# A change to a kernel

A Trainium2 kernel in Tile. Each change is traced through the code before it is run; then its result is given, and at the end why.

## The inputs

From the reference program:

~~~python
kernel_name = 'mk_metaformer_d2_conv_nchw256_4e8ece'
~~~

The reference program's inputs, by name, type and shape:

~~~text
x: float32 [2, 256, 64, 64]
L0_conv_w_qk: float32 [512, 256]
L0_conv_qk_g: float32 [512]
L0_conv_qk_b: float32 [512]
L0_conv_qk_m: float32 [512]
L0_conv_qk_v: float32 [512]
L0_conv_w_v: float32 [256, 256]
L0_conv_v_g: float32 [256]
L0_conv_v_b: float32 [256]
L0_conv_v_m: float32 [256]
L0_conv_v_v: float32 [256]
L0_conv_w_pe: float32 [256, 1, 5, 5]
L0_conv_pe_g: float32 [256]
L0_conv_pe_b: float32 [256]
L0_conv_pe_m: float32 [256]
L0_conv_pe_v: float32 [256]
L0_conv_w_proj: float32 [256, 256]
L0_conv_pr_g: float32 [256]
L0_conv_pr_b: float32 [256]
L0_conv_pr_m: float32 [256]
L0_conv_pr_v: float32 [256]
L0_ffn_U_i: float32 [256, 256]
L0_ffn_V_i: float32 [256, 256]
L0_ffn_b_i: float32 [256]
L0_ffn_U_f: float32 [256, 256]
L0_ffn_V_f: float32 [256, 256]
L0_ffn_b_f: float32 [256]
L0_ffn_U_c: float32 [256, 256]
L0_ffn_V_c: float32 [256, 256]
L0_ffn_b_c: float32 [256]
L0_ffn_U_o: float32 [256, 256]
L0_ffn_V_o: float32 [256, 256]
L0_ffn_b_o: float32 [256]
L1_conv_w_hw: float32 [32, 1, 3, 3]
L1_conv_b_hw: float32 [32]
L1_conv_w_w: float32 [32, 1, 1, 11]
L1_conv_b_w: float32 [32]
L1_conv_w_h: float32 [32, 1, 11, 1]
L1_conv_b_h: float32 [32]
L1_conv_ln_g: float32 [32]
L1_conv_ln_b: float32 [32]
L1_conv_in_proj_w: float32 [128, 32]
L1_conv_conv1d_w: float32 [64, 1, 4]
L1_conv_conv1d_b: float32 [64]
L1_conv_x_proj_w: float32 [34, 64]
L1_conv_dt_proj_w: float32 [64, 2]
L1_conv_dt_proj_b: float32 [64]
L1_conv_A_log: float32 [64, 16]
L1_conv_D: float32 [64]
L1_conv_out_proj_w: float32 [32, 64]
L1_ffn_gate_w: float32 [256, 8]
L1_ffn_gate_b: float32 [8]
L1_ffn_W1: float32 [8, 256, 512]
L1_ffn_b1: float32 [8, 512]
L1_ffn_W2: float32 [8, 512, 256]
L1_ffn_b2: float32 [8, 256]
~~~

## The kernel

This version passes the check below. Parts that the changes do not touch are left out, as marked.

~~~python
from contextlib import ExitStack
import numpy as np
import concourse.bass as bass
import concourse.tile as tile
from concourse import mybir
from concourse.bass import ds
from concourse.masks import make_identity
F32 = mybir.dt.float32
BF16 = mybir.dt.bfloat16
I32 = mybir.dt.int32
AF = mybir.ActivationFunctionType
ALU = mybir.AluOpType
AX = mybir.AxisListType
PSUM = bass.MemoryType.PSUM
P = 128
B, C, HH, WW = 2, 256, 64, 64
N = HH * WW
HEADS, HD, AREA = 8, 32, 4
NA = N // AREA
AROWS = HH // AREA
CH = 64
STEPS = N // CH
WARM = 14
# ... lines 24 to 26 left out
E, HID = 8, 512
TB, RB = 512, 256
# ... lines 29 to 38 left out
def window(d, size, lo=0, hi=None):
    hi = size if hi is None else hi
    return max(0, -(lo + d)), min(size, hi - lo - d)
class Shared:
    def __init__(self, tc, ctx, ap):
        nc = tc.nc
        cp = ctx.enter_context(tc.tile_pool(name="shared", bufs=1))
# ... lines 46 to 58 left out
        at = COL[name].start + i
# ... lines 60 to 70 left out
def area_attention(tc, sh, ap):
    nc, x = tc.nc, sh.x
    NM, NQ, GH = NA // P, NA // 512, HEADS // 2
    AREAS = [(b, a) for b in range(B) for a in range(AREA)]
    FULL, HALVES = slice(0, NA), [slice(512 * h, 512 * h + 512) for h in range(NQ)]
    with ExitStack() as ctx:
        cp = ctx.enter_context(tc.tile_pool(name="a_const", bufs=1))
        p1 = ctx.enter_context(tc.tile_pool(name="a_1", bufs=1))
# ... lines 79 to 81 left out
        ps2 = ctx.enter_context(tc.tile_pool(name="a_psum_2", bufs=1, space=PSUM))
        ctx.enter_context(tc.manual_schedule())
        for i, (b, a) in enumerate(AREAS):
# ... lines 85 to 88 left out
        for name in ("wq", "wk", "wv", "wpr"):
# ... lines 90 to 92 left out
        ones = cp.tile([P, HD], F32, name="ones")
        nc.gpsimd.memset(ones, 1.0)
# ... lines 95 to 98 left out
        held, xns, vhs, vts, qs, ks, kds, mxs, accs, ys, nms = ({} for _ in range(11))
        GROUPS = [(A, c) for A in range(len(AREAS)) for c in range(2)]
        HM = NM // NQ
# ... lines 102 to 107 left out
        def wide():
            return ps1.tile([P, 2, 512], F32, name="ps", tag="ps")
        def bank():
            return ps2.tile([P, 512], F32, name="po", tag="po")
        def temp(name, A):
            if (name, A) not in held:
                if early[0] is not None and A == 0:
# ... lines 115 to 118 left out
        def columns_of(half, part):
            return HALVES[half] if part is None else slice(512 * half + 256 * part, 512 * half + 256 * part + 256)
# ... lines 121 to 125 left out
        def area(A):
            b, a = AREAS[A]
            return x[:, :, b, a * NA : (a + 1) * NA]
        def average(src, to, half, more=None):
            ps = bank()
            for c in range(len(src)):
                nc.tensor.matmul(
                    ps, sh.mean_w, src[c][:, HALVES[half]], start=c == 0, stop=c == len(src) - 1
                )
            if more is None:
                nc.scalar.copy(to[:, HALVES[half]], ps)
            else:
                nc.scalar.activation(to[:, HALVES[half]], ps, AF.Identity, bias=more)
        def mean(A, half):
            average([area(A)[:, c] for c in range(2)], temp("pm", A), half)
        def mean_sum(A):
            mark(nc.vector.tensor_tensor(temp("pm", A), area(A)[:, 0], area(A)[:, 1], ALU.add))
# ... lines 143 to 148 left out
        def centre(A, c, at=FULL):
            if A not in xns:
                xns[A] = p1.tile([P, 2, NA], F32, name="xn")
            mark(nc.vector.tensor_tensor(xns[A][:, c, at], area(A)[:, c, at], temp("pm", A)[:, at], ALU.subtract))
        def square(A, c, at=FULL):
# ... lines 154 to 156 left out
        def root(A, part, at=FULL):
            n = (at.stop - at.start) // 32
            if part == 0:
# ... lines 160 to 163 left out
            elif part == 3:
                y = held.pop(("root", at.start))
# ... lines 166 to 169 left out
            else:
                cut = slice((part - 1) * n // 2, part * n // 2)
                y, t = held["root", at.start][:, cut], held["turned", at.start][:, cut]
                nc.gpsimd.tensor_tensor(y, t, minus_half.to_broadcast([P, n // 2]), ALU.pow)
        def scale(A, c, at=FULL):
# ... lines 175 to 177 left out
        def v_half(A, c, half):
            if A not in vhs:
                vhs[A] = p2.tile([P, 2, AROWS + 4, WW], F32, name="vh")
            ps, r0 = bank(), 2 + half * AROWS // NQ
            project(w["wv"], c, columns(xns[A]), HALVES[half], ps)
# ... lines 183 to 189 left out
        def v_tokens(A, c, half):
            blocks = bank().rearrange("p (m d) -> p m d", d=P)
            src = vhs[A][:, c, 2 : 2 + AROWS].rearrange("p r w -> p (r w)")
            if half == 0:
                vts[A, c] = p2.tile([P, NM, P], F32, name="vt")
# ... lines 195 to 198 left out
        def rows_of(wt, G, half, s, t, out, ps, part):
            A, c = GROUPS[G]
            ps = bank() if ps is None else ps
            at = columns_of(half, part)
# ... lines 203 to 205 left out
        def query(G, half, part=None, ps=None):
            if not part:
                if half == 0:
                    nms[G] = p2.tile([P, NQ, GH, NM], F32, name="nm")
                qs[G, half] = p2.tile([P, 512], F32, name=f"q{half}")
            rows_of(w["wq"], G, half, s_qk, t_qk, qs[G, half], ps, part)
        def key(G, half, ps=None):
# ... lines 213 to 220 left out
        CHUNKS += [(i, n) for i in range(HM, NM) for n in range(NQ)]
        def maxima(G, at):
            i, n = CHUNKS[at] if G == 0 else divmod(at, 2)
            keys = ks[G, n] if G == 0 else ks[G, 0] if n else kds[G]
            tiles, made = [wide(), wide()], []
            for h in range(GH):
                made.append(nc.tensor.matmul(
# ... lines 228 to 239 left out
            else:
                for h in range(GH):
# ... lines 242 to 246 left out
            return made[1].ins
        def join(G, half, eng=nc.gpsimd):
            nm = nms[G][:, :, :, HM * half : HM * half + HM]
            rest = p1.tile([P, GH, HM], F32, name="rest")
            parts = held["parts"] = p1.tile([P, GH, 3, HM], BF16, name="parts")
            least = nm[:, 0]
            if G == 0:
                nc.vector.tensor_tensor(rest, nm[:, 0], nm[:, 1], ALU.min)
                least = rest
            for i in range(2):
# ... lines 257 to 265 stand in the diff
            rows = p1.tile([n, P], BF16, name="rows")
            nc.scalar.copy(rows, ps)
            mxs[G, half] = p1.tile([P, 512], BF16, name=f"mx{half}")
            for h in range(GH):
                nc.sync.dma_start(
                    mxs[G, half][HD * h : HD * h + 3].rearrange("k (i n) -> k i n", n=P),
                    rows[3 * HM * h : 3 * HM * (h + 1)],
                )
        def taps(A):
            vh, a = vhs[A], AREAS[A][1]
            for lower in range(2):
                for c in range(2):
# ... lines 278 to 283 left out
                    for k in range(25):
# ... lines 285 to 289 left out
                        part = accs[A, c][:, r0:r1, w0:w1]
                        mark(nc.vector.scalar_tensor_tensor(
                            part, vh[:, c, 2 + r0 + dy : 2 + r1 + dy, w0 + dx : w1 + dx],
                            w_pe[:, c, k : k + 1], part, ALU.mult, ALU.add,
                        ))
                        yield
# ... lines 296 to 304 stand in the diff
            to = area(A)[:, co]
            nc.scalar.activation(to, to, AF.Identity, bias=t_pr[:, co : co + 1])
        def scores(G, n, m):
            tiles, k = [wide(), wide()], ks[G, m // HM]
            for h in range(GH):
                at = slice(HD * h, HD * h + 3)
# ... lines 311 to 314 left out
            for h in range(GH):
# ... lines 316 to 319 left out
            exs = []
            for i in range(2):
                exs.append(pe.tile([P, 2, 512], F32, name=f"{'ex' if m % 4 else 'sx'}{i}", bufs=2))
                nc.scalar.activation(exs[i], tiles[i], AF.Exp, scale=HD**-0.5)
            return exs
        values_of = [None]
        def on_columns(to, h, lhs, exs, first, last):
            nc.tensor.matmul(
                to[head(h)], lhs, exs[h // 2][:, h % 2], start=first, stop=last, tile_position=(0, HD * h)
            )
        def values(G, n, m, exs):
            A, c = GROUPS[G]
            if m == 0:
                values_of[0] = ps2.tile([P, 512], F32, name="av_o")
            for h in range(GH):
                on_columns(values_of[0], h, vts[A, c][:, m, head(h)], exs, m == 0, m == NM - 1)
            if m == NM - 1:
# ... lines 337 to 346 stand in the diff
            nc.vector.reciprocal(small, turned.rearrange("p (k i) -> p k i", i=32)[:, :, 0])
            nc.vector.transpose(
                total.rearrange("p (k i) -> p k i", i=32), small.unsqueeze(2).to_broadcast([P, 512 // 32, 32])
            )
            mark(nc.vector.tensor_tensor(y, y, total, ALU.mult))
        with ExitStack() as own:
# ... lines 353 to 359 left out
            s_pr, t_pr = fold("pr", 2)
# ... lines 361 to 377 left out
            first, second = (norm(at, half) for half, at in enumerate(HALVES))
            next(first)
            next(first)
# ... lines 381 to 383 left out
            for _ in first:
                pass
            query(0, 0, None, wide()[:, 0])
            key(0, 0, wide()[:, 0])
# ... lines 388 to 394 left out
            for _ in second:
# ... lines 396 to 398 left out
            key(0, 1, wide()[:, 0])
# ... lines 400 to 409 left out
            place(0, 0)
# ... lines 411 to 417 left out
        BEFORE = {2: [(0, place, 1)], 14: [(1, place, 0)]}
        BEFORE_AREA = [{4: [(1, square_sum)], 10: [(1, scale, 1)]}, {}]
        BEHIND = [
# ... lines 421 to 426 left out
        BEHIND_AREA = [
            {
                0: [(1, mean_of_sum, 1)], 1: [(-1, shift, 0)], 3: [(0, v_tokens, 0, 1)],
                4: [(1, variance_of_sum, 0)], 5: [(1, variance_of_sum, 1), (-1, shift, 1)], 6: [(0, v_tokens, 1, 0)],
                7: [(-1, output, 0, 0)], 8: [(-1, output, 1, 0, 0)], 9: [(-1, output, 0, 1)],
                12: [(-1, output, 1, 0, 1)], 14: [(0, v_tokens, 1, 1)],
            },
            {
                1: [(1, v_half, 0, 0)], 3: [(1, v_half, 1, 0), (2, mean_sum)], 5: [(-1, output, 1, 1)],
# ... lines 436 to 439 left out
        LATE = {11: [(1, join, 0)], 15: [(2, key_difference), (1, join, 1)]}
        LATE_AREA = [
            {
                1: [(1, centre, 0), (1, centre, 1)], 2: [(1, square, 0)], 3: [(1, square, 1)],
                4: [(-1, add_taps, 1)], 5: [(1, root, 0)], 6: [(1, root, 1)], 7: [(1, root, 2)],
                9: [(1, root, 3), (1, scale, 0)],
            },
            {15: [(0, add_taps, 0)]},
        ]
        BEFORE_FIRST = {0: [(1, query, 1)], 5: [(0, place, 1)], 14: [(1, place, 0)]}
        BEHIND_FIRST = {**BEHIND[0], 0: [(1, key, 1)], 1: []}
        BEHIND_AREA_FIRST = {**BEHIND_AREA[0], 0: []}
        LATE_FIRST = {0: [(1, key_difference)], 3: [(0, join, 1)], **LATE}
        AHEAD = {t: [(1, t)] for t in range(16)}
        order = [(0, 8 + i) for i in range(8)] + [(1, i) for i in range(16)]
        AHEAD_FIRST = dict(AHEAD)
        for t in range(16):
            AHEAD_FIRST[t] = [order.pop(0) for _ in range(2 if t < 8 else 1)]
        TAPS = [
# ... lines 459 to 464 stand in the diff
        ]
        def works(G, t, *tables):
            A, c = GROUPS[G]
            mine, around = tables
            plan = [(f, G + k, a, len(GROUPS)) for k, f, *a in mine.get(t, ())]
            plan += [(f, A + k, a, len(AREAS)) for k, f, *a in around.get(t, ())]
            for f, at, a, end in plan:
                if 0 <= at < end:
                    f(at, *a)
        at_end = mybir.DependencyInfo(mybir.DependencyClass.Sync, mybir.DependencyReason.DATA)
        pending, due, total = None, {}, None
        conv = iter(())
        for g in range(16 * len(GROUPS)):
            G, t = divmod(g, 16)
            A, c = GROUPS[G]
            n, m = divmod(t, NM)
# ... lines 481 to 494 stand in the diff
                    mm = maxima(G + k, at)
            if m == 0:
# ... lines 497 to 543 stand in the diff
    nc.vector.tensor_scalar(f, v, eps, None, ALU.add)
    nc.vector.tensor_scalar(a, f, -0.5, None, ALU.mult)
    nc.vector.tensor_scalar(i, f.bitcast(I32), 1, None, ALU.logical_shift_right)
    nc.vector.tensor_copy(f, i)
    nc.vector.tensor_scalar(f, f, -1.0, float(0x5F3759DF), ALU.mult, ALU.add)
    nc.vector.tensor_copy(i, f)
    y = i.bitcast(F32)
    yield y
    for _ in range(3):
# ... lines 553 to 557 left out
def three_parts(nc, pool, rest, name):
# ... lines 559 to 561 left out
    part = pool.tile(shape, BF16, name=f"{name}_part")
    for i in range(3):
        nc.vector.tensor_copy(part, rest)
        nc.vector.tensor_copy(parts[32 * i : 32 * i + 1], part[32 * i : 32 * i + 1])
        if i < 2:
            nc.vector.tensor_tensor(rest, rest, part, ALU.subtract)
    return parts
def recurrence(tc, sh, ap, mx, chunks):
    nc, x, tok = tc.nc, sh.x, sh.tok
    xn, xrows = mx.xn, mx.xrows
    M, K = B * CH, 4
    AFTER, EARLY = STEPS - 16, 4
    with ExitStack() as ctx:
        cp = ctx.enter_context(tc.tile_pool(name="r_const", bufs=1))
# ... lines 576 to 582 left out
        def halve():
            for k in range(2):
                for c in range(2):
                    nc.vector.tensor_scalar(v[:, k, c], v[:, k, c], 0.5, None, ALU.mult)
# ... lines 587 to 595 left out
        def normalise(tag, steps, again):
            with ExitStack() as own:
# ... lines 598 to 635 left out
                ready, last = measure(raw.pop(0)), None
                for g, j in enumerate(steps):
                    if g + 2 < len(steps):
                        raw[g + 2] = turn(steps[g + 2])
                    now, ready = ready, measure(raw.pop(g + 1)) if g + 1 < len(steps) else None
                    back = scale(*now)
                    if last is not None:
                        nc.scalar.copy(*last)
                    last = xs[:, :, j : j + K].rearrange("p c k m -> p c (k m)"), back.rearrange("p c k m -> p c (k m)")
                nc.scalar.copy(*last)
# ... lines 646 to 649 left out
        def run(pool, ps, m, xin, h, hc, houts, beside=None, ahead=None, kept=None, onward=None):
            late = len(houts) - (WARM if kept is not None else 0)
            def begin(j):
                banks = [ps.tile([P, 4, P], F32, name=f"z{c}") for c in range(2)]
                z = [[t[:, g, :m] for g in range(3)] for t in banks]
                if j >= late:
                    apart = beside.bank()
                    held = kept(j - late).rearrange("p c (g m) -> p c g m", g=3)
                    for c in range(2):
                        z[c][1] = apart[:, c, :m]
# ... lines 660 to 662 left out
                    nc.tensor.matmul(
                        apart[:, :, :m], sh.ident, held[:, :, 1], start=True, stop=False, skip_group_check=True
# ... lines 665 to 674 left out
            def gates(now, c, t=None, some=tuple(reversed(GATES))):
                t = pool.tile([P, 3, m], F32, name=f"t{c}") if t is None else t
                for g in some:
# ... lines 678 to 681 left out
            def next_cell(t, c):
                cell = pool.tile([P, m], F32, name=f"cell{c}")
                nc.vector.scalar_tensor_tensor(cell, t[:, 0], 1.0, t[:, 2], ALU.add, ALU.mult)
                if hc is not None:
# ... lines 686 to 694 left out
            def shift(a):
                return a.rearrange("p (b s) -> p b s", b=B)[:, :, : CH - 1]
            z, banks = begin(0)
            for j, out in enumerate(houts):
# ... lines 699 to 703 left out
                for c, g, k in order if h is not None else ():
# ... lines 705 to 708 left out
                turned = beside.turn(j - 1) if beside is not None and j else None
                if ahead is not None and ahead.main:
# ... lines 711 to 713 left out
                if ahead is not None and not ahead.main:
# ... lines 715 to 726 left out
                else:
                    parts = []
                    for c in range(2):
# ... lines 730 to 733 left out
                        if onward is None or j + 1 < len(houts):
                            two_states(out[:, c], hc_new[:, c], *parts[c])
                        else:
                            two_states(*(a[:, c, :, 1:] for a in onward[0]), *(shift(a) for a in parts[c]))
                    if onward is not None and j + 1 == len(houts):
                        for c in range(2):
                            two_states(*(a[:, c] for a in onward[1]), *parts[c])
                if turned is not None:
                    beside.add(j - 1, turned)
                    beside.tick(j > 56, j >= late)
                if ahead is not None:
                    ahead.after(j, here, banks)
                h, hc = out, hc_new
            if beside is not None:
                beside.add(len(houts) - 1, beside.turn(len(houts) - 1))
            return h, hc
        class Ahead:
            def __init__(self, xp, ps):
# ... lines 752 to 756 left out
                self.main, self.kept = False, {}
            def bank(self):
                return self.ps.tile([P, 2, C], F32, name="two", tag="two")
            def head(self, made):
                self.made = made
                self.pairs = [*range(STEPS - WARM, STEPS, 2), *range(AFTER, STEPS - WARM, 2)]
                dummy = made.tile([P, 1], F32, name="dummy")
                self.minus_half = made.tile([P, 1], F32, name="minus_half")
                nc.gpsimd.memset(self.minus_half, -0.5)
                nc.scalar.activation(dummy, sh.eps5, AF.Sqrt)
                self.take(0)
                self.measure(0)
                self.take(1)
                for i, eng, to in ((0, nc.vector, self.raw(-1)), (1, nc.gpsimd, self.raw(1))):
                    at = self.steps(i)
                    inv, less = self.inv[:, at], self.less[:, at]
                    if i == 1:
                        self.measure(1)
                    nc.scalar.activation(inv, self.mv[:, at, 1], AF.Sqrt, bias=sh.eps5)
                    nc.vector.reciprocal(inv, inv)
                    nc.vector.scalar_tensor_tensor(less, self.mv[:, at, 0], -1.0, inv, ALU.mult, ALU.mult)
                    self.head_scale(eng, i, to)
# ... lines 779 to 785 stand in the diff
                self.pool_root(self.steps(i))
                self.head_scale(nc.gpsimd, i, self.raw(i))
            def pool_root(self, at):
                inv, less = self.inv[:, at], self.less[:, at]
                nc.gpsimd.tensor_scalar(inv, self.mv[:, at, 1], 1e-5, None, ALU.add)
                nc.gpsimd.tensor_tensor(inv, inv, self.minus_half.to_broadcast([P, at.stop - at.start]), ALU.pow)
# ... lines 792 to 795 left out
            def take(self, i):
                self.turn_head(i)
                self.keep_head(i)
            def turn_head(self, i):
                self.taken = self.bank()
# ... lines 801 to 816 left out
            def head_back(self, i, xt):
                two = self.bank().rearrange("p a (b m) -> p a b m", b=2)
# ... lines 819 to 821 left out
            def back(self, j):
                if self.main:
# ... lines 824 to 829 left out
                for j0 in range(4 * (j - 1), 4 * j, 2) if 0 < j <= AFTER // 4 else ():
                    two = self.bank()
# ... lines 832 to 836 left out
            def turn_back(self, q):
                two = self.bank().rearrange("p c k -> p (c k)")[:, :C].rearrange("p (c m) -> p c m", c=2)
                back_step(two, self.xt.pop(q))
                self.back_at = q, two
            def keep_u(self, i, z):
                held = xs[:, 1, 4 + 6 * (i % 4) : 10 + 6 * (i % 4)].rearrange("p a m -> p (a m)")
                held = held.rearrange("p (c n) -> p c n", c=2)
                for c in range(2):
                    nc.scalar.copy(held[:, c], z[c][:, 0:3].rearrange("p g m -> p (g m)"))
                nc.sync.dma_start(mx.u_rows[i], held)
            def fetch_u(self, i):
                held = xs[:, :, 3 * i : 3 * i + 3].rearrange("p c a m -> p c (a m)")
# ... lines 849 to 854 stand in the diff
                    self.keep_u(j + 1, z)
                if self.main and 30 <= j < 30 + WARM:
                    self.fetch_u(j - 30)
                if not self.main and j + 2 < len(self.pairs):
                    self.keep_head(j + 2)
                    self.measure(j + 2)
                    self.head_root(j + 2)
                if not self.main:
                    self.measure_turned()
                if not self.main and j + 1 < len(self.pairs):
                    self.head_back(j + 1, self.raw(j + 1))
                if not self.main and j == 7:
                    mx.prepare(self.made, self.bank()[:, 0, : B * DI])
                if self.main and EARLY <= j + 2 < AFTER or not self.main and j >= WARM - EARLY:
                    q, two = self.back_at
                    nc.scalar.copy(xs[:, :, q], two)
                if self.main:
# ... lines 872 to 903 left out
        class Beside:
# ... lines 905 to 907 left out
            def bank(self):
                return self.ps.tile([P, 2, C], F32, name="two", tag="two")
            def turn(self, j):
                turned = self.bank()[:, 0]
# ... lines 912 to 914 left out
            def add(self, j, turned):
# ... lines 916 to 921 left out
                if j + 1 in self.ends:
                    by_pool = self.minus_half is not None and STEPS - WARM <= j < STEPS - 1
                    self.roots.append((self.pool_root if by_pool else self.root)(self.start, j + 1, self.mv))
                    self.start = j + 1
            def pool_root(self, j0, j1, mv):
                n, part = j1 - j0, slice(j0, j1)
# ... lines 928 to 930 left out
                nc.gpsimd.tensor_tensor(mx.less[:, part], mv[:, :n, 0], inv[:, :n], ALU.mult)
                nc.gpsimd.tensor_scalar(mx.less[:, part], mx.less[:, part], -1.0, None, ALU.mult)
                nc.gpsimd.tensor_scalar(mx.more[:, part], inv[:, :n], 1.0, None, ALU.add)
                self.norms += [(j0 + i, inv[:, i : i + 1]) for i in range(n)]
                yield
            def root(self, j0, j1, mv):
                n, part = j1 - j0, slice(j0, j1)
# ... lines 938 to 940 left out
                else:
                    y = self.pool.tile([P, n], F32, name="last")
# ... lines 943 to 946 left out
                nc.vector.scalar_tensor_tensor(mx.less[:, part], mv[:, :n, 0], -1.0, y, ALU.mult, ALU.mult)
                nc.vector.tensor_scalar(mx.more[:, part], y, 1.0, None, ALU.add)
                self.norms += [(j0 + i, inv[:, i : i + 1]) for i in range(n)]
                yield
            def norm(self):
                w, inv = self.norms.pop(0)
# ... lines 953 to 956 left out
            def add_norm(self, by_pool=False):
                w = self.left.pop(0)
# ... lines 959 to 963 left out
            def half_stats(self):
                while self.rest_of:
                    w = self.rest_of.pop(0)
                    nc.vector.bn_stats(mx.half[:, w, 0], tok[:, w, :P])
            def step(self):
                if self.roots and next(self.roots[0], self) is self:
                    self.roots.pop(0)
            def tick(self, fast=False, by_pool=False):
                if self.left:
                    self.add_norm(by_pool)
                for _ in range(1 + fast):
# ... lines 975 to 985 left out
        if chunks:
            made = ctx.enter_context(tc.tile_pool(name="r_made", bufs=1))
            mx.begin()
            sp = ctx.enter_context(tc.tile_pool(name="r_step", bufs=2))
# ... lines 990 to 993 left out
            first = cp.tile([P, 2, 2, M], F32, name="first")
            nc.gpsimd.memset(first, 0.0)
            ahead.head(made)
            guess, one = mx.guess, mx.one
            nc.gpsimd.memset(one, 1.0)
            tail = [xs[:, :, j] for j in range(STEPS - WARM, STEPS)]
            outs = [lambda: sp.tile([P, 2, M], F32, name="hw")] * WARM
            ways = (
                [first[:, i].rearrange("p c (b s) -> p c b s", b=B) for i in range(2)],
                [guess[:, i] for i in range(2)],
            )
            run(sp, ps, M, tail, None, None, outs, None, ahead, None, ways)
            ahead.main = True
# ... lines 1007 to 1010 left out
            h, hc = run(sp, ps, M, steps, first[:, 0], first[:, 1], steps, beside, ahead, ahead.kept.get)
            beside.rest()
            for i, t in enumerate((h, hc)):
                nc.vector.tensor_tensor(guess[:, i], guess[:, i], t, ALU.subtract)
            for b in range(B):
                last = slice(CH * (b + 1) - 1, CH * (b + 1))
                nc.gpsimd.memset(guess[:, :, :, last], 0.0)
            return beside.left
        mx.begin()
        with ExitStack() as own:
            made = own.enter_context(tc.tile_pool(name="r_made2", bufs=1))
            pc = own.enter_context(tc.tile_pool(name="r_psum_made", bufs=1, space=PSUM))
            own.enter_context(tc.manual_schedule())
            mx.prepare(made, pc.tile([P, 512], F32, name="made")[:, : B * DI])
            nc.gpsimd.memset(xn[:, :, 0:1], 0.0)
            nc.gpsimd.memset(xn[:, :, WW + 1 :], 0.0)
            halve()
        normalise("2", range(0, STEPS, K), True)
        load_tokens()
        with ExitStack() as own:
            wp = own.enter_context(tc.tile_pool(name="r_seq", bufs=1))
            sp = own.enter_context(tc.tile_pool(name="r_seq_step", bufs=2))
# ... lines 1033 to 1055 left out
def states_off(tc, guess, one, flag, ps):
# ... lines 1057 to 1065 left out
    total = ps.tile([P, 512], F32, name="total", tag="m")
    nc.tensor.matmul(total[0:1, 0:1], good, one[:, 0:1], start=True, stop=True)
    yield
    nc.vector.tensor_scalar(flag, total[0:1, 0:1], float(off.shape[1] * P), None, ALU.is_lt)
    yield
class Mixers:
    def __init__(self, tc, ctx, sh, ap, half, xrows):
# ... lines 1073 to 1075 left out
        cp = ctx.enter_context(tc.tile_pool(name="m_const", bufs=1))
# ... lines 1077 to 1085 left out
        self.half = half
# ... lines 1087 to 1097 left out
        self.ones = cp.tile([96, P], BF16, name="m_ones")
# ... lines 1099 to 1106 left out
        at = 4 * B * DI
# ... lines 1108 to 1114 left out
    def prepare(self, tp, both):
# ... lines 1116 to 1122 left out
        nc.tensor.matmul(both, *self.parts, start=True, stop=True)
        nc.vector.tensor_copy(self.w_dt, both)
# ... lines 1125 to 1133 left out
        nc.gpsimd.memset(self.ones, 1.0)
# ... lines 1135 to 1137 left out
    def add_norm(self, eng, w):
        part = self.sh.tok[:, w, :P]
        eng.tensor_scalar(part, part, self.more[:, w : w + 1], self.less[:, w : w + 1], ALU.mult, ALU.add)
    def convolutions(self, pool, ps):
        nc, xn, tok = self.tc.nc, self.xn, self.sh.tok
        def bank(name):
            return ps().tile([P, 512], F32, name=name, tag="m")
        def begin(at, n):
            pc = bank("pc").rearrange("p (c w) -> p c w", w=WW)[:, :n]
            bias = self.b_conv[:, at : at + n].unsqueeze(2).to_broadcast([96, n, WW])
            nc.tensor.matmul(pc, self.ones, bias, start=True, stop=False, skip_group_check=True)
# ... lines 1149 to 1170 left out
        def turn(at):
            pt = bank("pt").rearrange("p (i m) -> p i m", m=P)
# ... lines 1173 to 1198 left out
        bands = [at for at, _ in pieces if at is not None]
        ready = [fetch(*bands.pop(0))]
        for at, work in pieces:
            w = ready.pop(0) if at is not None else None
            if not ready and bands:
                ready.append(fetch(*bands.pop(0)))
# ... lines 1205 to 1208 left out
    def centre(self, pool, lo, hi, wide):
# ... lines 1210 to 1216 left out
        wide.tensor_tensor(halves, halves, m.unsqueeze(3).to_broadcast(all_), ALU.subtract)
        sq = pool.tile(all_, F32, name=f"c_sq{n}")
        if wide is nc.gpsimd:
            wide.tensor_tensor(sq, halves, halves, ALU.mult)
# ... lines 1221 to 1224 left out
        if wide is nc.gpsimd:
            nc.vector.tensor_scalar(v, v, 1.0 / GC, None, ALU.mult)
            *_, v = root_steps(nc, pool, v, few, 1e-5)
# ... lines 1228 to 1231 left out
        wide.tensor_tensor(halves, halves, v.unsqueeze(3).to_broadcast(all_), ALU.mult)
        yield
    def run(self, left, check=None):
# ... lines 1235 to 1238 left out
        with ExitStack() as ctx:
            p1 = ctx.enter_context(tc.tile_pool(name="m_1", bufs=1))
# ... lines 1241 to 1246 left out
            def bank(name):
                return psum[0].tile([P, 512], F32, name=name, tag="m")
            def temp(name):
                tag = "wm" if name == "rows" and temps[-1] is pt else name
# ... lines 1251 to 1254 left out
            def before_line(now, before):
                xl = now["xl"] = p2.tile([P, 4 + ML], F32, name="xl")
                if before is None:
# ... lines 1258 to 1261 left out
            def line(now, i):
                now["line"] = []
                for h in range(2):
                    part = bank("part")
                    now["line"].append(part)
                    for c in range(4):
                        at = CN * i + 4 * h + c
                        for half in range(2):
                            for b in range(B):
                                r = slice(64 * b, 64 * b + 64)
                                to = part[GC * b : GC * (b + 1), c * P : (c + 1) * P]
# ... lines 1273 to 1278 left out
            def line_out(now, apart):
                g, b_ = (sh.col(n, 0, 0, BC) for n in ("ln_g", "ln_b"))
                for h, part in enumerate(now.pop("line")):
                    for up in range(2):
                        to = now["xl"][BC * up : BC * (up + 1), 3 + up + 512 * h : 3 + up + 512 * (h + 1)]
                        if apart and up:
                            nc.vector.tensor_scalar(to, part[:BC], g, b_, ALU.mult, ALU.add)
                        else:
                            nc.scalar.activation(to, part[:BC], AF.Identity, scale=g, bias=b_)
            def gate(now, at):
                pz = now["pz", at.start] = bank("pz")
                to = slice(3 + at.start, 3 + at.stop)
                nc.tensor.matmul(pz, self.w_in[:BC, BD : 2 * BD], now["xl"][:BC, to], start=True, stop=True)
            def gate_out(now):
                zs = now["zs"] = p1.tile([P, ML], F32, name="zs")
                each_half(lambda at: nc.scalar.activation(zs[:, at], now.pop(("pz", at.start)), AF.Silu))
            def inner(now, at):
                pu = now["pu", at.start] = bank("pu")
# ... lines 1297 to 1299 left out
            def inner_out(now):
                u = now["u"] = p1.tile([P, ML], F32, name="u")
                each_half(
                    lambda at: nc.scalar.activation(u[:, at], now.pop(("pu", at.start)), AF.Silu, bias=sh.col("c1_b"))
                )
            def b_and_c(now, at):
                pbc = now["pbc", at.start] = bank("pbc")
# ... lines 1307 to 1322 left out
            def step_sizes(now, at):
                pd = now["pd", at.start] = bank("pd")
                nc.tensor.matmul(pd, self.w_dt, now["u"][:, at], start=True, stop=True)
            def absolute(now):
                e, _ = now["e"], now["top"] = temp("e"), temp("top")
# ... lines 1328 to 1330 left out
            def positive(now, at, apart):
                pd = now.pop(("pd", at.start))
                if apart:
# ... lines 1334 to 1351 left out
            def whole(now, eng):
# ... lines 1353 to 1356 left out
            parts = [{} for _ in range(N // ML)]
            first = parts[0]
            last = len(parts) - 1
            with ExitStack() as own:
                pool = own.enter_context(tc.tile_pool(name="m_pre", bufs=1))
                psum[0] = own.enter_context(tc.tile_pool(name="m_psum_m", bufs=8, space=PSUM))
                temps.append(own.enter_context(tc.tile_pool(name="m_pre_t", bufs=1)))
                before_line(first, None)
# ... lines 1365 to 1367 left out
                for _ in range(3):
# ... lines 1369 to 1376 left out
                line(first, 0)
                line_out(first, True)
                each_half(lambda at: inner(first, at))
                inner_out(first)
                nc.scalar.activation(self.a_neg, sh.prm[:, COL["A_log"]], AF.Exp)
                nc.gpsimd.tensor_scalar(self.a_neg, self.a_neg, -1.0, None, ALU.mult)
                for _ in others:
# ... lines 1384 to 1386 left out
                each_half(lambda at: step_sizes(first, at))
                absolute(first)
                exponent(first, False)
                each_half(lambda at: positive(first, at, True))
                nc.vector.tensor_scalar(first["wm"], first["e"], 1.0, None, ALU.add)
                logarithm(first)
                each_half(lambda at: b_and_c(first, at))
                b_first(first, nc.vector.tensor_copy)
                each_half(lambda at: b_rest(first, at))
                nc.vector.tensor_scalar(first["wm"], first["wm"], -1.0, None, ALU.add)
                lost(first, nc.vector)
                b_second(first)
                c_out(first, 0)
                found(first, nc.vector)
# ... lines 1401 to 1465 left out
                nc.vector.tensor_tensor(to, to, parts[i].pop("po"), ALU.add)
            def beside(i, n):
                now, new = parts[i], parts[i + 1] if i < last else None
# ... lines 1469 to 1536 left out
def experts(tc, sh, ap, out, half, left):
    nc, tok = tc.nc, sh.tok
    NH, T, K = HID // P, B * N, TB // P
    NBLK = 2 * T // RB + E - 1
    TILES, J = T // P, RB // P
    OFTEN = 2 * T // RB + E // 2
    NB = NBLK + NBLK % 2
    with ExitStack() as ctx:
        cp = ctx.enter_context(tc.tile_pool(name="e_const", bufs=1))
# ... lines 1546 to 1562 left out
        place = cp.tile([P, RB], BF16, name="place")
        nc.vector.tensor_copy(place, numbers)
        counted = cp.tile([P, NB, 2], BF16, name="counted")
# ... lines 1566 to 1585 left out
        best, total = (cp.tile([P, TILES], F32, name=n) for n in ("best", "total"))
        work = cp.tile([P, 2, TILES], F32, name="work")
        held = ctx.enter_context(ExitStack())
# ... lines 1589 to 1595 left out
        def normalise(p2, logits, halves):
            with ExitStack() as own:
# ... lines 1598 to 1701 left out
                last = gates(3)
# ... lines 1703 to 1710 left out
        def choose(p1, logits, half):
            at = slice(half * TILES // 2, (half + 1) * TILES // 2)
            pr, left, *picks = (t[:, at] for t in p1)
            of, first = (work[:, i, at] for i in range(2))
# ... lines 1715 to 1748 left out
        def route():
            with ExitStack() as own:
                p1 = own.enter_context(tc.tile_pool(name="e_r1", bufs=1))
# ... lines 1752 to 1758 left out
                with tc.tile_pool(name="e_n2", bufs=4) as p2:
                    normalise(p2, logits, [lambda h=h: choose(chosen, logits, h) for h in range(2)])
                ps = own.enter_context(tc.tile_pool(name="e_psum_r", bufs=1, space=PSUM))
                both = p1.tile(full, BF16, name="both")
                nc.vector.tensor_tensor(both, picks[0], picks[1], ALU.add)
                count = ps.tile([P, E * TILES], F32, name="count")
# ... lines 1765 to 1779 left out
                ones = p1.tile([P, E], F32, name="ones")
# ... lines 1781 to 1790 left out
                slots = p1.tile([P, TILES, 2], F32, name="slots")
# ... lines 1792 to 1794 left out
                whole = p1.tile([P, TILES, 2], I32, name="whole")
                part = p1.tile([P, TILES, 2], I32, name="part")
# ... lines 1797 to 1819 left out
                wide = [t.rearrange("p i t e -> p (i t e)").bitcast(BF16) for t in pairs]
# ... lines 1821 to 1865 left out
                space = ps.tile([P, J, C], F32, name="py")[:, 0] if lo == 0 else None
# ... lines 1867 to 1897 left out
                    py = ps.tile([P, J, C], F32, name="py")
# ... lines 1899 to 1955 left out
        def combine():
            with ExitStack() as own:
# ... lines 1958 to 1960 left out
                for g in range(T // TB):
                    b, n0 = g * TB // N, g * TB % N
                    y = [p4.tile([P, K, C], F32, name=f"y{i}") for i in range(2)]
                    for i in range(2):
                        at = i * T + g * TB
                        got = nc.sync.dma_start(y[i], results[at : at + TB].rearrange("(p k) d -> p k d", k=K))
                        for put in puts:
                            tc.add_manual_dep(got.ins, put, landed, reason="all results first")
                    po = ps.tile([P, 2, P, K], F32, name="po")
# ... lines 1970 to 1993 left out
def body(tc, ap, out):
    with ExitStack() as ctx:
        sh = Shared(tc, ctx, ap)
        area_attention(tc, sh, ap)
        own = ctx.enter_context(tc.tile_pool(name="statistics", bufs=1))
        half = own.tile([P, WW, 2, 6], F32, name="half")
# ... lines 2000 to 2028 left out
    for to in range(HH):
# ... lines 2030 to 2102 left out
~~~

## The check

Each version is built for the chip and then run in the instruction-level simulator with its race detector on. The run must end, and the outputs must be finite and agree with the reference within bounds. A version can fail by a data race, a semaphore race, a deadlock, NaN or inf, wrong values, a read of memory that it has not written, or a refusal by the build. The simulator fills memory that was never written with NaN and refuses most reads of bytes that still belong to an earlier tile. Tile gives a tile its slot at its first write; tiles of one tag take their slots in the order in which the code first writes them, while other ready work may be reordered; a deadlock over slots is found when the kernel is built. The race detector takes semaphore waits and drains, with what follows from them, as order. Queue order serves between TensorE's matmuls and transposes, except in the row-tile case below; on another engine it does not order a compute instruction's write after an earlier compute instruction's read, whatever the distance. It also counts as data races, when nothing orders them, two engines on one PSUM bank and 32-partition quadrant, reads included; two matmuls from different row tiles of one tiling mode into one bank and quadrant; and two Pool instructions in which different Q7 cores both read or both write the same 16 partitions, the cores being counted from each operand's start partition. A wait on an engine's compute instruction covers its earlier compute instructions. Most reads of SBUF or PSUM bytes last written under another tensor's name are refused, padding included.

## Change 1, to the kernel above

~~~diff
--- before.py
+++ after.py
@@ -257,9 +257,9 @@
                 eng.tensor_copy(parts[:, :, i], least)
                 eng.tensor_tensor(rest if i == 0 else parts[:, :, 2], least, parts[:, :, i], ALU.subtract)
                 least = rest
-        def place(G, half):
+        def place(G, half, apart=False):
             n = GH * 3 * HM
-            ps = bank()[:n, :P]
+            ps = (wide()[:, 0] if apart else bank())[:n, :P]
             nc.tensor.matmul(
                 ps, held.pop("parts").rearrange("p h k i -> p (h k i)"), ident_b, start=True, stop=True
             )
@@ -296,9 +296,9 @@
         def add_taps(A, c):
             y = ys[A, c]
             mark(nc.vector.tensor_tensor(y, y, accs.pop((A, c)).rearrange("p r w -> p (r w)"), ALU.add))
-        def output(A, co, half, part=None):
+        def output(A, co, half, part=None, apart=False):
             at = columns_of(half, part)
-            ps, to = bank()[:, : at.stop - at.start], area(A)[:, co, at]
+            ps, to = (wide()[:, 0] if apart else bank())[:, : at.stop - at.start], area(A)[:, co, at]
             project(w["wpr"], co, lambda k: ys[A, k], at, ps)
             mark(nc.vector.scalar_tensor_tensor(to, ps, s_pr[:, co : co + 1], to, ALU.mult, ALU.add))
         def shift(A, co):
@@ -337,10 +337,18 @@
                 if n == 0:
                     ys[A, c] = p3.tile([P, NA], F32, name="y")
                 nc.scalar.copy(ys[A, c][:, HALVES[n]], values_of[0])
-        def sums(G, n, exs):
-            ps = bank()
-            for h in range(GH):
-                on_columns(ps, h, ones, exs, True, True)
+        counted = [None]
+        def count_up(n, m, exs, whole):
+            if m == 1:
+                counted[0] = bank()
+            for some in {0: (), 2: (), 5: (whole, exs)}.get(m, (exs,)):
+                for h in range(GH):
+                    on_columns(counted[0], h, ones, some, m == 1, m == NM - 1)
+        def sums(G, n, exs, ps=None, made=False):
+            if not made:
+                ps = bank() if ps is None else ps
+                for h in range(GH):
+                    on_columns(ps, h, ones, exs, True, True)
             y, turned, total = ys[GROUPS[G]][:, HALVES[n]], exs[0][:, 0], exs[0][:, 1]
             nc.vector.transpose(turned, ps)
             small = p1.tile([P, 512 // 32], F32, name="small")
@@ -459,6 +467,10 @@
             [3, 0, 1, 1, 1, 0, 1, 2, 2, 0, 0, 2, 3, 1, 2, 0],
             [5, 1, 2, 1, 3, 0, 3, 2, 3, 1, 2, 2, 3, 1, 2, 0],
         ]
+        BEFORE_LAST = {2: [(0, place, 1, True)]}
+        TAPS_LAST = [3, *[2] * 14, 0]
+        BEHIND_AREA_LAST = {5: [(-1, output, 1, 1, None, True)], 10: [(0, shift, 0)], 13: [(0, shift, 1)]}
+        LATE_AREA_LAST = {12: [(0, add_taps, 0)]}
         TAPS_FIRST = [
             [0, 0, 0, 0, 1, 1, 1, 1, 1, 1, 2, 2, 3, 2, 3, 2],
             [2, 1, 2, 2, 2, 2, 2, 2, 2, 1, 2, 2, 2, 2, 2, 2],
@@ -481,14 +493,15 @@
             new = G == 0
             if t == 0 and c == 0:
                 conv = taps(A)
-            if g == 16 * len(GROUPS) - 3:
-                for co in range(2):
-                    to = area(A)[:, co]
-                    nc.vector.tensor_scalar(to, to, t_pr[:, co : co + 1], None, ALU.add)
+            tail = G == len(GROUPS) - 1
             exs = scores(G, n, m)
             if pending is not None:
                 values(*pending)
-            works(G, t, BEFORE_FIRST if new else BEFORE, BEFORE_AREA[c])
+                if pending[0] == len(GROUPS) - 1:
+                    count_up(*pending[1:], first)
+                    if t == NM:
+                        sums(G, 0, total, counted[0], True)
+            works(G, t, BEFORE_FIRST if new else BEFORE_LAST if tail else BEFORE, BEFORE_AREA[c])
             mm, last_op = None, latest[0]
             for k, at in (AHEAD_FIRST if new else AHEAD).get(t, ()):
                 if G + k < len(GROUPS):
@@ -497,47 +510,57 @@
                 first = exs
             if m % 4 == 0:
                 total = exs
-            if m % 4 == 3:
+            if m % 4 == 3 and not tail:
                 add = nc.gpsimd.tensor_tensor(total[1], total[1], pending[3][1], ALU.add)
                 if mm is not None:
                     tc.add_manual_dep(add.ins, mm.name, at_end, reason="beside the reductions")
                     tc.add_manual_dep(add.ins, last_op.name, at_end, reason="beside the reductions")
-            for i in ((), (0, 1), (0,), (0, 1))[m % 4]:
+            for i in ((0, 1) if m == 2 else ()) if tail else ((), (0, 1), (0,), (0, 1))[m % 4]:
                 nc.gpsimd.dma_start(total[i], exs[i], accum_op=ALU.add)
-            count = (TAPS_FIRST if A == 0 else TAPS)[c][t]
+            count = TAPS_LAST[t] if tail else (TAPS_FIRST if A == 0 else TAPS)[c][t]
             if t % 2 == 0:
                 for _ in range(count):
                     next(conv, None)
-            works(G, t, BEHIND_FIRST if new else BEHIND[c], BEHIND_AREA_FIRST if new else BEHIND_AREA[c])
+            around = BEHIND_AREA_FIRST if new else BEHIND_AREA_LAST if tail else BEHIND_AREA[c]
+            works(G, t, BEHIND_FIRST if new else BEHIND[c], around)
             if g in due:
-                sums(*due.pop(g))
+                sums(*due.pop(g), wide()[:, 0] if tail else None)
             if t % 2:
                 for _ in range(count):
                     next(conv, None)
-            if m in (5, 6):
+            if m in (5, 6) and not tail:
                 mark(nc.vector.tensor_tensor(total[m - 5], total[m - 5], first[m - 5], ALU.add))
-            works(G, t, LATE_FIRST if new else LATE, LATE_AREA[c])
+            works(G, t, LATE_FIRST if new else LATE, LATE_AREA_LAST if tail else LATE_AREA[c])
             pending = G, n, m, exs
-            if m == NM - 1:
+            if m == NM - 1 and not tail:
                 due[g + 3] = G, n, total
-        values(*pending)
         last = len(AREAS) - 1
         acc = accs.pop((last, 1)).rearrange("p r w -> p (r w)")
-        for half, at in enumerate(HALVES):
-            if half == 1:
-                for g in sorted(due):
-                    sums(*due[g])
+        def with_taps(at):
             y = ys[last, 1][:, at]
             nc.vector.tensor_tensor(y, y, acc[:, at], ALU.add)
-            outs = [wide()[:, 0] for _ in range(2)]
-            for k in range(2):
-                for co, ps in enumerate(outs):
-                    nc.tensor.matmul(
-                        ps, w["wpr"][:, k, co * P : (co + 1) * P], ys[last, k][:, at], start=k == 0, stop=k == 1
-                    )
+        def outputs(at, outs, k):
+            for co, ps in enumerate(outs):
+                nc.tensor.matmul(
+                    ps, w["wpr"][:, k, co * P : (co + 1) * P], ys[last, k][:, at], start=k == 0, stop=k == 1
+                )
+        def take(at, outs):
             for co, ps in enumerate(outs):
                 to = area(last)[:, co, at]
                 nc.vector.scalar_tensor_tensor(to, ps, s_pr[:, co : co + 1], to, ALU.mult, ALU.add)
+        with_taps(HALVES[0])
+        values(*pending)
+        count_up(*pending[1:], first)
+        sums(len(GROUPS) - 1, 1, total, counted[0], True)
+        both = wide()
+        outs = [both[:, 0], both[:, 1]], [wide()[:, 0] for _ in range(2)]
+        for k in range(2):
+            outputs(HALVES[0], outs[0], k)
+        outputs(HALVES[1], outs[1], 0)
+        with_taps(HALVES[1])
+        take(HALVES[0], outs[0])
+        outputs(HALVES[1], outs[1], 1)
+        take(HALVES[1], outs[1])
 def root_steps(nc, pool, v, shape, eps, name="ir"):
     a, f, t = (pool.tile(shape, F32, name=f"{name}_{n}") for n in "aft")
     i = pool.tile(shape, I32, name=f"{name}_i")
@@ -779,7 +802,6 @@
                     if i == 0:
                         self.head_back(0, to)
                 nc.scalar.activation(dummy, sh.eps5, AF.Tanh)
-                halve()
             def steps(self, i):
                 return slice(self.pairs[i], self.pairs[i] + 2)
             def head_root(self, i):
@@ -849,6 +871,8 @@
                 nc.sync.dma_start(held, mx.u_rows[i])
                 self.kept[i] = held
             def after(self, j, now, z):
+                if not self.main and j == 0:
+                    halve()
                 if not self.main and j == 0:
                     self.keep_u(0, now)
                 if not self.main and z is not None:
~~~

### Trace

1. The hunks in order.
   - `place` gains `apart`: its PSUM tile is `wide()[:, 0]` (ps1, tag "ps") in place of `bank()` (ps2, tag "po").
   - `output` gains the same switch.
   - `count_up` is new. It accumulates the `ones` sums of the exponentials in one "po" bank over a half. `sums` takes a given or finished `ps`.
   - New tables for the last group: `BEFORE_LAST`, `TAPS_LAST`, `BEHIND_AREA_LAST`, `LATE_AREA_LAST`.
   - Loop, for `tail` (G = 15): the DVE bias add goes, `count_up` follows `values`, and the Pool add, most accumulating DMAs and the `first` adds go.
   - Epilogue: rewritten with `with_taps`, `outputs`, `take`; three `wide()` tiles.
   - `halve()` moves from `head` to `after`, at `j == 0` of the warm-up run.

2. Arithmetic of the denominator. NA = 1024, NM = 8, 16 groups. Is each of the eight key tiles counted once?
   - `{0: (), 2: (), 5: (whole, exs)}.get(m, (exs,))` gives m=0 none, m=1 exs1 with start, m=2 none, m=3 exs3, m=4 exs4, m=5 `first` and exs5, m=6 exs6, m=7 exs7 with stop.
   - In the tail the only DMA is at `m == 2`. There `total` is still the m=0 pair, so `first` becomes exs0+exs2.
   - The sum is complete. `count_up(5)` comes at t=6, after the DMA is written, and the tile dependency makes PE wait for it.
   - `values` for m=0 is issued at t=1, before the DMA alters exs0, so its reader is ahead of the write. This closes.

3. Which `first` and `total` are seen? At t=8, `count_up` and `sums(G, 0, total, counted[0], True)` run before `first = exs` and `total = exs`. So `total` is the m=4 pair of n=0. Its readers, `values(4)` and `count_up(4)` at t=5, are done in program order, and `sums` may use it as scratch. `values` with m=7 first copies `values_of[0]` to `ys`, then `sums` scales it. At the end `total` is the m=4 pair of n=1. Closed.

4. Slots of the exponentials, two per name.
   - "sx" order in the tail: m0n0, m4n0, m0n1, m4n1. The tile written at t=8 needs m0n0 free; its last reader is `count_up(5)` at t=6. The one at t=12 needs m4n0 free; its last use is `sums` at t=8.
   - "ex" order: 1,2,3,5,6,7. Tile 3 needs tile 1 read (t=2), tile 5 needs tile 2 read by `values` (t=3) and by the t=2 DMA, tile 6 needs tile 3 (t=4), tile 7 needs tile 5 (t=6). At n=1, tile 1 (t=9) needs tile 6 (t=7), tile 2 (t=10) needs tile 7 (t=8).
   - The previous group's `total` slot is asked for at t=4, and its `sums` comes at t=2. Every release precedes its request.

5. The "po" bank. ps2 has `bufs=1`, and the block is under `manual_schedule`. `counted[0]` is held from t=2 to t=8 and from t=10 to the end. Any `bank()` in between would wait for a release that is issued later, a deadlock. Who calls `bank()`?
   - `place(15, 1)` at t=2: `BEFORE_LAST` passes True, so `wide()`. The t=14 `place` would be for group 16, out of range anyway.
   - `due` from group 14, half 1, is g+3, tail t=2: called with `wide()[:, 0]`.
   - `output` at t=5: `(-1, output, 1, 1, None, True)` binds co=1, half=1, part=None, apart=True, so `wide()`.
   - `BEHIND[c]` (lines 421 to 426) is left out. `AHEAD` runs `maxima(G + 1, t)` during G, so queries and keys of group 15 must exist before G = 15. Entries for groups above 15 are dropped by `at < end`. No printed entry calls `bank()` for G itself.
   - Tail halves no longer enter `due`. No printed conflict remains.

6. Zero regions. `on_columns` writes head h at quadrant h with start only at m=1. The Trainium skill's PSUM page says `first_mm` clears a bank only over the written quadrants, so the four heads do not clear one another. `av_o` is another bank. K is 128 rows in all four (`ones` is [P, 32]), so the row tile is the same; the column tiles write separate quadrants. `nc.vector.transpose(turned, ps)` reads a finished bank behind Tile's dependency. Closed.

7. `wide()` users. At t=2: two for scores, one for `place` (read by ACT copy), one for `sums` (read by DVE). Each has its reader issued before the tile that reuses the slot. `place` uses 48 rows and 128 columns, inside one bank.
   - The epilogue holds three at once: `both`, and two for `outs[1]`, before the first `take`. With only two slots the third tile would wait for `take(HALVES[0], outs[0])`. The pool line of ps1 is left out.
   - The 8 banks less "po" and "av_o" leave 6, room for exactly three 2-bank tiles, so three fit. The printed lines show no smaller count.

8. Epilogue order. `with_taps(HALVES[0])` needs half 0 of `ys[7, 1]` scaled (t=8) and all taps issued. Outputs k=0 read `ys[7, 0]`, which got its last scaling at t=2 and its taps at t=12. `outputs(HALVES[0], outs[0], 1)` follows `with_taps(HALVES[0])`. `sums` for half 1 precedes `with_taps(HALVES[1])`, which precedes `outputs(HALVES[1], outs[1], 1)`. Each of the four banks gets start at k=0 and stop at k=1. Closed.

9. Taps. `TAPS_LAST` totals 3 + 28 + 0 = 31; the replaced row [5,1,2,1,3,0,3,2,3,1,2,2,3,1,2,0] totals 31. With 19 from c=0 the area has 50, and the first area has 20 + 30 = 50.
   - Does `add_taps(7, 0)` at t=12, which pops `accs[7, 0]`, come too early? By then 19 + 3 + 24 = 46 yields have run. The nesting `for lower` then `for c` puts the c=1 lower part last, a quarter of the work if the parts are equal; 4 yields remain. They belong to c=1. The skipping lines are left out, but the shown nesting supports this.

10. Bias of the last area. The removed DVE add at t=13 is replaced by `shift(7, 0)` at t=10 and `shift(7, 1)` at t=13 on ACT, once each, before `take` adds to the same x. The in-place adds commute, and Tile orders ACT against DVE. Area 6 got its shifts at G = 14. `output(6, 1, 1)` is still present, and the unseen lines 436 to 439 could hold another k ≤ 0 entry only if values of area 7 were still missing; `v_tokens(0, 1, 1)` at c=0, t=14 is the last part of these. Closed as far as printed.

11. `halve()`. Does any matmul use `v` before it is halved?
   - Step 0 of the warm-up has `h` None, and `for c, g, k in order if h is not None else ()` skips the recurrent matmuls. `ahead.after(0, ...)` ends step 0, so step 1 is the first reader.
   - If `v` also held the input weights, `begin(0)` and `begin(1)` would read unhalved data. The cell uses `(t + 1) * ...`, which gives a doubled state, and that calls for halved recurrent weights only; xs is not doubled. The definition of `v` is left out.
   - It runs once: the second run has `self.main` True, and the fallback calls its own.

12. Names: `first` is bound at m=0 of each half before `count_up` meets m=5. `counted`, `tail`, `around`, `take` and `outputs` do not replace a name read later in `area_attention`. The operands of `count_up` and `outputs` are F32 into PSUM from PE only, legal.

13. Weighing. No fault followed from the printed lines. The riskiest new access is the long hold of the single "po" bank, closed by the `apart` arguments and `sums(*due.pop(g), wide()[:, 0] if tail else None)`. Remaining doubts are the unseen ps1 count, the unseen tables and the meaning of `v`. The forecast is that the version passes.

Verdict before the run: it passes the check (chance of passing: 83 in 100).

### Result

The version passed the check.

## Why change 1 passed

A near version deadlocked:

~~~text
DeadlockException: Deadlock detected!
Tile po_9932 (needed by I-9933, InstMatmult from kernel.py::263) is waiting for a slot of tag 'po' (without tag= or offset=, a tile's tag is its name) of pool 'a_psum_2' (bufs=1); all of that tag's slots are held by po_9927.
If the tiles on a line above must be live at the same time, raise bufs= for their tag or give some of them another tag.
  line 2122, in kernel: with tile.TileContext(nc) as tc:
~~~

From that version to this one:

~~~diff
--- before.py
+++ after.py
@@ -258,7 +258,7 @@
                 eng.tensor_tensor(rest if i == 0 else parts[:, :, 2], least, parts[:, :, i], ALU.subtract)
                 least = rest
-        def place(G, half):
+        def place(G, half, apart=False):
             n = GH * 3 * HM
-            ps = bank()[:n, :P]
+            ps = (wide()[:, 0] if apart else bank())[:n, :P]
             nc.tensor.matmul(
                 ps, held.pop("parts").rearrange("p h k i -> p (h k i)"), ident_b, start=True, stop=True
@@ -468,4 +468,5 @@
             [5, 1, 2, 1, 3, 0, 3, 2, 3, 1, 2, 2, 3, 1, 2, 0],
         ]
+        BEFORE_LAST = {2: [(0, place, 1, True)]}
         TAPS_LAST = [3, *[2] * 14, 0]
         BEHIND_AREA_LAST = {5: [(-1, output, 1, 1, None, True)], 10: [(0, shift, 0)], 13: [(0, shift, 1)]}
@@ -501,5 +502,5 @@
                     if t == NM:
                         sums(G, 0, total, counted[0], True)
-            works(G, t, BEFORE_FIRST if new else BEFORE, BEFORE_AREA[c])
+            works(G, t, BEFORE_FIRST if new else BEFORE_LAST if tail else BEFORE, BEFORE_AREA[c])
             mm, last_op = None, latest[0]
             for k, at in (AHEAD_FIRST if new else AHEAD).get(t, ()):
~~~

The risk was the single `po` slot. `bank()` draws from `a_psum_2` with `bufs=1`, and `count_up` writes its tile first at m == 1, so group 15 holds that slot from t=2 until `sums(G, 0, total, counted[0], True)` at t=8, and again from t=10 into the epilogue. At t=2 `count_up` is issued just before `works(...)`.

In the near version that call reached `BEFORE = {2: [(0, place, 1)], ...}`, whose `ps = bank()[:n, :P]` asked for a second `po` tile. Its holder could be released only by matmuls and a `sums` issued later.

The message gives the waiting tile `po_9932`, needed by matmul I-9933 in `place`, and `po_9927` as holder. It does not name the holder's source line; it is likely `counted[0]`.

The only differing lines give `place` an `apart` argument, add `BEFORE_LAST = {2: [(0, place, 1, True)]}` and select it when `tail`, so that `place` uses `wide()[:, 0]`. The other printed callers in the held spans avoid `po` too: `output` passes `True`, and `sums(*due.pop(g), wide()[:, 0] if tail else None)` covers the sum due at t=2.

The rule comes from the message and the check text: a tile's slot is taken at first write, and tiles of one tag are first written in code order. No skill page gives the order within a tag.

On a chip. No chip run of this version is shown, and a pass in the simulator leaves that open.

The trace in hindsight. The forecast was right. Step 5 decided it: it gave the spans of the hold, t=2 to t=8 and t=10 to the end, and found `place(15, 1)` at t=2 diverted to `wide()`, which is the near version's fault. Recounts agree: 48 rows in `place`, 31 taps in both rows, 19 + 31 = 50, and 46 yields by t=12. Step 5 rested on the left-out `BEHIND`, step 7 on the left-out ps1 pool and an inferred three slots, step 9 on left-out skipping lines (the printed loops alone allow 2 × 2 × 25 = 100 yields), and step 11 on the unseen meaning of `v`. The pass settles these for this build and simulator only.

To carry over. When a change keeps a tile of a `bufs=1` tag live across several loop trips under `manual_schedule`, list every helper called in that span that draws the same tag, including those reached through schedule tables, and check that each takes another tag, or raise `bufs=`.
